# A change to a kernel

A Trainium2 kernel in raw Bass. Each change is traced through the code before it is run; then its result is given, and at the end why.

## The inputs

From the reference program:

~~~python
kernel_name = 'mk_vit_tower_d2_tok_img256_r4_b7e58d'
~~~

The reference program's inputs, by name, type and shape:

~~~text
x: float32 [8, 3, 128, 128]
L0_tok_Wp: float32 [768, 64]
L0_tok_bp: float32 [64]
L0_tok_W1: float32 [2, 64]
L0_tok_b1: float32 [64]
L0_tok_W2: float32 [64, 64]
L0_tok_b2: float32 [64]
L0_attn_gamma: float32 [64]
L0_attn_beta: float32 [64]
L0_attn_Wq: float32 [64, 256]
L0_attn_Wk: float32 [64, 256]
L0_attn_Wv: float32 [64, 256]
L0_attn_Wg: float32 [64, 256]
L0_attn_bg: float32 [256]
L0_attn_Wo: float32 [256, 64]
L0_attn_bo: float32 [64]
L0_ffn_Wr: float32 [64, 64]
L0_ffn_br: float32 [64]
L0_ffn_W1: float32 [64, 64, 128]
L0_ffn_b1: float32 [64, 128]
L0_ffn_W2: float32 [64, 128, 64]
L0_ffn_b2: float32 [64, 64]
L1_attn_W1: float32 [64, 64]
L1_attn_W2: float32 [64, 64]
L1_attn_bias: float32 [64]
L1_attn_memory_weights: float32 [41, 64]
L1_ffn_route_id: int32 [64]
L1_ffn_Wi: float32 [128, 64]
L1_ffn_bi: float32 [128]
L1_ffn_Wr: float32 [2, 16, 128, 128]
L1_ffn_br: float32 [2, 16, 128]
L1_ffn_Ws: float32 [2, 1, 128, 128]
L1_ffn_bs: float32 [2, 1, 128]
L1_ffn_Wo: float32 [64, 128]
L1_ffn_bo: float32 [64]
~~~

## The kernel

This version passes the check below. Parts that the changes do not touch are left out, as marked.

~~~python
from contextlib import ExitStack
import concourse.bass as bass
from concourse import mybir
F32 = mybir.dt.float32
F32R = mybir.dt.float32r
BF16 = mybir.dt.bfloat16
I32 = mybir.dt.int32
U32 = mybir.dt.uint32
ALU = mybir.AluOpType
ACT = mybir.ActivationFunctionType
AX = mybir.AxisListType
P = 128
B, CH, IMG, PATCH = 8, 3, 128, 16
NP = IMG // PATCH
T = NP * NP
N = B * T
J = N // P
TJ = T // J
D = 64
HEADS, HC = 8, 32
E, HID = 64, 128
TAPS = 40
PAIRS = TAPS // 2 + 1
NL, NE = 2, 16
EPS = 1e-5
SCALE = 1.0 / (HC ** 0.5) / (T ** 0.5)
POS = dict(grid=(3, N), pos_w1=(3, D))
EARLY = dict(ident=(P, P), fold=(P, D), pos_w2=(D + 2, D), gamma=(P, 1), beta=(P, 1),
             bg=(P, HEADS), expert_no=(P, E), off_head=(D, D), part_no=(P, 1), bo_row=(P, D))
LATE = dict(route=(P, T), wr=(D + 1, E), b1_t=(HID, E), b2e=(E, D), w2c=(P, D), mw_t=(P, PAIRS + 1), w1c=(D, D),
            bias_row=(P, D), wi_t=(D, HID), bi=(HID, 1), bs=(HID, NL), ws=(HID, NL * HID), br=(NE, NL * HID),
            wo2_t=(HID, D), bo2_row=(P, D))
KB = CH * PATCH * PATCH // P
Z_BANKS = (0, 2, 5, 7)
Y_BANKS = (3, 6, 4, 1)
QUAD = len(Z_BANKS)
RING = 6
LEAD = 4
HELD = QUAD * LEAD
QUAD_AFTER = (5, 7, 10, 12, 15, 18, 20, 23, 25, 28)
DVE_RELUS = (13, 15, 17, 19)
SUM_BANKS = (0, 2)
TURN_PAIR = 3
PE_PAIRS = 10
HALVES = (slice(0, N // 2), slice(N // 2, N))
EMB_BANKS, POS_BANK, X1_BANKS = (0, 1), 6, (6, 7)
X2_BANKS, X3_BANKS, X4_BANKS = (6, 7), (4, 7), (4, 5)
O_BANKS = (6, 7, 1, 0)
QKV_BANKS = (0, 1, 6, 7, 4, 5)
ATT_BANK = 3
VT_BANKS = (4, 5)
WO_BANK = 2
BR_BANKS = (6, 7)
TOK_BANKS, TAP_BANK, T4_BANKS = (2, 4), 3, (0, 2)
B2_TURN_BANK = 0
POS_W2_AT = sum(EARLY[n][1] for n in list(EARLY)[:list(EARLY).index("pos_w2")])
WI_AT = sum(LATE[n][1] for n in list(LATE)[:list(LATE).index("wi_t")])
TOKEN_BANKS = (1, 2, 3, 7)
HID_BANKS = (4, 6, 5, 0)
GROUPS = N // NP
CHUNK = GROUPS // J
PITCH = 40
OWN = 27
GATE_STEP = 4
WARM = dict(wait=6, patches=3, norm_0=6, turned_0=2, att_turned=1, norm_1=8,
            turned_1=2, norm_2=2, norm_3=2)
def build_tower(nc, I, out):
    with ExitStack() as ctx:
        def sb(name, shape, dt=F32):
            return ctx.enter_context(nc.sbuf_tensor(name, shape, dt))
        def sem(name):
            return ctx.enter_context(nc.semaphore(name))
        banks = ctx.enter_context(nc.psum_tensor("banks", [P, 8, 512], F32))
        bank = [banks[:, i, :] for i in range(8)]
        gates_dram = nc.dram_tensor("gates_dram", (E, N), F32, kind="Internal")
# ... lines 76 to 78 left out
        def part(tile, table, name, height=None):
            at = 0
            for n, (rows, cols) in table.items():
                if n == name:
                    return tile[0:height or rows, at:at + cols]
                at += cols
        ident = part(early, EARLY, "ident")
# ... lines 86 to 94 left out
        bo_row = part(early, EARLY, "bo_row")
# ... lines 96 to 99 left out
        w2c = part(late, LATE, "w2c")
        mw_t = part(late, LATE, "mw_t")
        w1c = part(late, LATE, "w1c")
        bias_row = part(late, LATE, "bias_row")
# ... lines 104 to 109 left out
        bo2_row = part(late, LATE, "bo2_row")
        wide = sb("wide", [P, 8 * N])
        patches = wide[:, 0:KB * N].rearrange("p (k n) -> p k n", k=KB)
        wp = sb("wp", [P, KB, D])
        zeros = sb("zeros", [P, N], BF16)
        pos_hid = sb("pos_hid", [D + 2, N])
        pos_w2 = wide[0:D + 2, 7 * N:7 * N + D]
        room = sb("room", [P, 5 * TJ * D])
        emb_half = room[:, 9 * N:10 * N]
        h0b = sb("h0b", [P, J, D])
        h1 = sb("h1", [P, J, D])
        h2b = sb("h2b", [P, J, D])
        h3b = sb("h3b", [P, J, D])
        h4 = sb("h4", [P, J, D])
        stats = sb("stats", [P, J, 6])
        mean_var = sb("mean_var", [P, J, 2])
# ... lines 126 to 129 left out
        centred = sb("centred", [P, J, D])
        xn = sb("xn", [P, J, D])
# ... lines 132 to 161 left out
        chosen = sb("chosen", [P, 2, J, E])
# ... lines 163 to 168 left out
        mw_rel = sb("mw_rel", [P, PAIRS])
        wc = sb("wc", [P, PE_PAIRS, D])
        x_taps = prod
        w_total = sb("w_total", [D, D])
        total_rep = chosen[0:D, 0, 0:2, :].rearrange("p j e -> p (j e)").rearrange("p (l b) -> p l b", b=B)
        xn_two = wide[:, 7 * N:8 * N].rearrange("p (j r d) -> p j r d", j=J, r=2)
        x_once = wide[0:D, 7 * N:8 * N].rearrange("p (b t) -> p b t", b=B)
        xp = sb("xp", [P, B + N])
        total = sb("total", [D, B])
# ... lines 178 to 197 left out
        routed = sem("routed")
        dma_w1 = [sem(f"dma_w1_{k}") for k in range(4)]
        zeroed = sem("zeroed")
# ... lines 201 to 206 left out
        emb_kept_dve = sem("emb_kept_dve")
        tok_made = sem("tok_made")
        var_ready = sem("var_ready")
        std_ready = sem("std_ready")
        x_norm = sem("x_norm")
        x1_turned = sem("x1_turned")
        mn_a = sem("mn_a")
# ... lines 214 to 225 left out
        att_turned = sem("att_turned")
# ... lines 227 to 230 left out
        x2_turned = sem("x2_turned")
# ... lines 232 to 245 left out
        c_kept = sem("c_kept")
# ... lines 247 to 253 left out
        logits_read = sem("logits_read")
        t3_made = sem("t3_made")
        x3_turned = sem("x3_turned")
        xp_first = sem("xp_first")
        xp_second = sem("xp_second")
        total_ready = sem("total_ready")
        total_kept = sem("total_kept")
        wc_ready = sem("wc_ready")
# ... lines 262 to 277 left out
        h_kept = sem("h_kept")
        h1_kept = sem("h1_kept")
        def routed_weights(g):
            for tile, n in ((w_own, OWN), (w_qkvg_old, 8), (w_mn_old, 1), (w_room, 6), (w_gexp_old, 4), (w_wo_old, 2), (w1_old, E // 4)):
                if g < n:
                    return tile[:, g, :, :]
                g -= n
        def groups(l, first, count):
            return spaced[l][:, first * PITCH:(first + count) * PITCH].rearrange("p (g c) -> p g c", c=PITCH)[:, :, 0:NP]
        def window(l, g):
            first = g * PITCH - g % 4 * NP
            return spaced[l][:, first:first + 32]
        def over(first):
            return banks[:, first:first + J, 0:D].rearrange("p (s j) d -> p s j d", s=2)
        def pairs(two):
            a, b = two
            return banks[:, a:b + 1:b - a, 0:2 * D].rearrange("p s (j d) -> p s j d", d=D)
        def by_two(tile):
            return tile[:, :, :].rearrange("p (s j) d -> p s j d", s=2)
        def expert_of(n):
            return n % 2 * E // 2 + n // 2
        def relus_by_dve(n):
            return sum(1 for k in DVE_RELUS if k < n)
# ... lines 301 to 332 left out
        def _(pool):
            steps = [0]
            def kept(ins):
                steps[0] += 1
                ins.then_inc(pool_step, 1)
                pool.wait_ge(pool_step, steps[0])
            filled = [0]
            def fill(tile, value):
                filled[0] += 1
                nc.gpsimd.memset(tile, value).then_inc(zeroed, 1)
                pool.wait_ge(zeroed, filled[0])
            fill(zeros[:, :], 0.0)
            fill(pos_hid[D:D + 2, :], 1.0)
            fill(eps[:, 0:1], EPS)
            fill(eps[:, 1:2], EPS * EPS)
            fill(x2_one[D:D + 1, :], 1.0)
            fill(mask_t[:, :], 0.0)
            nc.gpsimd.memset(spaced[1], 0.0).then_inc(spaced_clear, 1)
            pool.wait_ge(emb_made, 2)
            nc.gpsimd.memset(spaced[0], 0.0).then_inc(spaced_clear, 1)
            pool.wait_ge(dma["late"], 16)
            kept(nc.gpsimd.tensor_tensor(mw_rel[:, :], mw_t[:, 0:PAIRS], mw_t[:, PAIRS:PAIRS + 1].to_broadcast([P, PAIRS]), ALU.subtract))
            kept(nc.gpsimd.tensor_tensor(wc[:, :, :], mw_rel[:, 0:PE_PAIRS].unsqueeze(2).to_broadcast([P, PE_PAIRS, D]),
                                         w2c.unsqueeze(1).to_broadcast([P, PE_PAIRS, D]), ALU.mult))
            kept(nc.gpsimd.tensor_copy(wc[0:D, 0, :], w1c))
            nc.gpsimd.tensor_tensor(w_total[:, :], mw_t[0:D, PAIRS:PAIRS + 1].to_broadcast([D, D]), w2c[0:D],
                                    ALU.mult).then_inc(wc_ready, 1)
            pool.wait_ge(wc_ready, 1)
            pool.wait_ge(spaced_clear, NL)
            kept(nc.gpsimd.tensor_tensor(ws_t[:, :, :], ws.rearrange("p (l o) -> p l o", l=NL), ident.unsqueeze(1).to_broadcast([P, NL, P]), ALU.add))
            pool.wait_ge(dma["experts"], 16)
            for e in range(NE):
                nc.gpsimd.tensor_tensor(w_experts[:, :, e, :], w_experts[:, :, e, :], ws_t[:, :, :], ALU.add).then_inc(summed, 1)
            pool.wait_ge(summed, NE)
            in_own, in_attention = OWN, OWN + 21
            for g in range(GROUPS):
                if g == in_own:
                    pool.wait_ge(proj_made, 2 * 4)
                    pool.wait_ge(o_made, 2)
                    pool.wait_ge(h1_made, 1)
                elif g >= in_attention:
                    pool.wait_ge(h_made, 2 * (g - in_attention) + 2)
                y, b = g // B, g % B
                e = pool.value_load(route[0:1, b * NP + y:b * NP + y + 1], min_val=0, max_val=NE - 1)
                nc.gpsimd.tensor_copy(routed_weights(g), w_experts[:, :, bass.ds(e, 1), :].rearrange("h l e o -> h l (e o)")).then_inc(routed, 1)
        @block.scalar
        def _(act):
            A = nc.scalar.activation
            def root(n, scale, which):
                act.wait_ge(var_ready, J * (n + 1))
                A(std[:, :], mean_var[:, :, 1], ACT.Sqrt, bias=eps[:, which:which + 1], scale=scale).then_inc(std_ready, 1)
            def load_table(func, k):
                A(table_turn[:, k:k + 1], eps[:, 0:1], func).then_inc(table_step, 1)
            act.dma_start(pos_table[:, :], I["pos"]).then_inc(dma["pos"], 16)
            act.dma_start(pos_w2, I["early"][0:D + 2, POS_W2_AT:POS_W2_AT + D]).then_inc(dma["pos_w2"], 16)
            act.wait_ge(zeroed, 4)
            load_table(ACT.Sqrt, 0)
            act.wait_ge(pos_made, 1)
            A(pos_hid[0:D, :].rearrange("p (t b) -> p t b", b=B), bank[POS_BANK][0:D, 0:T].unsqueeze(2).to_broadcast([D, T, B]),
              ACT.Relu).then_inc(pos_relu, 1)
            act.wait_ge(emb_made, 1)
            A(emb_half[:, HALVES[0]], bank[EMB_BANKS[0]][:, HALVES[0]], ACT.Copy).then_inc(emb_kept, 1)
            root(0, 1.0 + EPS, 1)
            load_table(ACT.Exp, 1)
            act.wait_ge(x1_turned, 1)
            A(mn_t[:, 0, :], bank[X1_BANKS[0]][:, 0:P], ACT.Identity, bias=beta, scale=gamma).then_inc(mn_a, 1)
            for m, dst in enumerate((q4, k4, v4)):
                act.wait_ge(proj_made, 1 + 2 * m)
                A(dst[:, :, 0:4, :].rearrange("p l h b -> p h l b"),
                  bank[QKV_BANKS[2 * m]][:, :].rearrange("p (h l b) -> p h l b", h=4, b=B), ACT.Copy).then_inc(proj_act, 1)
            act.wait_ge(sm_bias_ready, 1)
            A(sm_exp[:, :], sm[:, :], ACT.Exp, bias=sm_bias[:, 0:1], scale=SCALE, accum_out=sm_sum[:, 0:1]).then_inc(sm_exp_ready, 1)
            act.wait_ge(vt_made, 1)
            A(vt[:, 0:4, :].rearrange("p l c -> p (l c)"), bank[VT_BANKS[0]][:, :], ACT.Copy).then_inc(vt_act, 1)
            act.wait_ge(x_norm, 2)
            for h in range(HEADS):
                act.wait_ge(proj_made, 7 + h // 4)
                A(gexp[:, h, :, :].rearrange("p l b -> p (l b)"), bank[O_BANKS[2 + h // 4]][:, (h % 4) * P:(h % 4 + 1) * P], ACT.Tanh,
                  bias=half_bg[:, h:h + 1], scale=0.5).then_inc(g_half, 1)
            act.wait_ge(table_step, 1)
            load_table(ACT.Sqrt, 0)
# ... lines 414 to 416 left out
            act.wait_ge(b2_made, 1)
            A(b2_t[:, :], bank[B2_TURN_BANK][:, 0:E // 2], ACT.Copy).then_inc(b2_kept, 1)
            act.wait_ge(x2_turned, 2)
            A(x2_two[:, HALVES[1]], bank[X2_BANKS[1]][:, HALVES[0]], ACT.Copy).then_inc(x2_copied, 1)
            act.wait_ge(table_step, 2)
            load_table(ACT.Exp, 1)
            for s in range(E):
                if s in DVE_RELUS:
                    continue
                if s == GATE_STEP:
                    act.wait_ge(gap_ready, 1)
                    A(gap_exp[:, :], gap[:, :], ACT.Exp).then_inc(gap_exp_ready, 1)
                act.wait_ge(h_made, s // 2 + 1)
                if s >= HELD:
                    act.wait_ge(out_made, (s - HELD) // 2 + 1)
                A(hb[:, s % HELD, :], bank[Z_BANKS[s % QUAD]][:, :], ACT.Relu, bias=b1_t[:, expert_of(s):expert_of(s) + 1]).then_inc(h_relu, 1)
            act.wait_ge(table_step, 3)
            load_table(ACT.Sqrt, 0)
            root(2, 1.0, 0)
            act.wait_ge(x3_turned, 1)
            A(xp[:, HALVES[0]], bank[X3_BANKS[0]][:, HALVES[0]], ACT.Copy).then_inc(xp_first, 1)
            act.wait_ge(xp_first, 1)
            act.wait_ge(xp_second, 1)
            act.wait_ge(wc_ready, 1)
            i = PE_PAIRS + 1
            A(x_taps[:, i % 2, 2 * i * B:N], xp[:, 0:N - 2 * i * B], ACT.Identity, scale=mw_rel[:, i:i + 1]).then_inc(tap_act, 1)
            for b in range(B):
                A(x_once[:, b, :], xp[0:D, b:N:B], ACT.Copy, accum_out=total[:, b:b + 1]).then_inc(total_ready, 1)
            act.wait_ge(total_ready, B)
            A(total_rep[:, :, :], total[:, :].unsqueeze(1).to_broadcast([D, TJ, B]), ACT.Copy).then_inc(total_kept, 1)
            def keep_bias(l):
                act.wait_ge(bias_made, l + 1)
                A(bias_t[:, l, :, :].rearrange("p c o -> p (c o)"), bank[BR_BANKS[l]][:, :], ACT.Copy).then_inc(bias_kept, 1)
            keep_bias(0)
            act.wait_ge(conv_made, 1)
            for cols in HALVES:
                A(half[:, cols], bank[TAP_BANK][:, cols], ACT.Copy).then_inc(conv_kept, 1)
            root(3, 1.0, 0)
            keep_bias(1)
            act.wait_ge(x4_turned, 1)
            A(x4_t[:, 0:P].rearrange("p (y b x) -> p y b x", b=B, x=NP),
              bank[X4_BANKS[0]][:, P:2 * P].rearrange("p (y x b) -> p y b x", b=B, x=NP), ACT.Copy).then_inc(x4_kept, 1)
            act.wait_ge(spaced_clear, NL)
            for n in range(NL * J):
                l, c = n // J, n % J
# ... lines 462 to 464 left out
                A(groups(l, CHUNK * c, CHUNK), bank[HID_BANKS[c]][:, 0:P].rearrange("p (g x) -> p g x", x=NP), ACT.Relu,
                  bias=bi[:, 0:1] if l == 0 else bs[:, l - 1:l]).then_inc(ffn_relu, 1)
            for c in range(J - 1):
                act.wait_ge(ffn_made, J * NL + c + 1)
                A(ffn_out[:, c * P:(c + 1) * P].rearrange("p (y x b) -> p y b x", b=B, x=NP),
                  bank[HID_BANKS[c]][:, 0:P].rearrange("p (y b x) -> p y b x", b=B, x=NP), ACT.Relu,
                  bias=bs[:, NL - 1:NL]).then_inc(ffn_relu, 1)
        @block.vector
        def _(dve):
            V = nc.vector
            steps = [0]
            def count(ins):
                steps[0] += 1
                ins.then_inc(dve_step, 1)
            def settle():
                dve.wait_ge(dve_step, steps[0])
            def kept(ins):
                count(ins)
                settle()
            def keep(n, src, bias, dst):
                V.tensor_tensor(by_two(dst), src, bias.unsqueeze(1).unsqueeze(1).to_broadcast([P, 2, 2, D]), ALU.add).then_inc(h_kept, 1)
            def layer_norm(n, src, made, steps_of):
                for j in range(J):
                    if j % 2 == 0:
                        dve.wait_ge(made, steps_of[j // 2])
                    count(V.bn_stats(stats[:, j, :], src[:, j // 2, j % 2, :]))
                settle()
                for j in range(J):
                    V.bn_aggr(mean_var[:, j, :], stats[:, j, :]).then_inc(var_ready, 1)
                dve.wait_ge(var_ready, J * (n + 1))
                kept(V.tensor_tensor(by_two(centred), src, by_two(mean_var)[:, :, :, 0:1].to_broadcast([P, 2, 2, D]), ALU.subtract))
                dve.wait_ge(std_ready, n + 1)
                kept(V.reciprocal(rstd[:, :], std[:, :]))
                for s in range(2):
                    js = slice(2 * s, 2 * s + 2)
                    if n == 1:
                        V.tensor_tensor(xn_two[:, js, :, :], centred[:, js, :].unsqueeze(2).to_broadcast([P, 2, 2, D]),
                                        rstd[:, js].unsqueeze(2).unsqueeze(3).to_broadcast([P, 2, 2, D]), ALU.mult).then_inc(x_norm, 1)
                    else:
                        V.tensor_tensor(xn[:, js, :], centred[:, js, :], rstd[:, js].unsqueeze(2).to_broadcast([P, 2, D]), ALU.mult).then_inc(x_norm, 1)
            dve.wait_ge(dma["early"], 16)
            kept(V.tensor_scalar(half_bg[:, :], bg, 0.5, None, ALU.mult))
            dve.wait_ge(emb_made, 2)
            V.tensor_copy(emb_half[:, HALVES[1]], bank[EMB_BANKS[1]][:, HALVES[0]]).then_inc(emb_kept_dve, 1)
            layer_norm(0, pairs(TOK_BANKS), tok_made, (1, 2))
            keep(0, pairs(TOK_BANKS), bo_row, h0b)
            dve.wait_ge(x1_turned, 2)
            V.tensor_scalar(mn_t[:, 1, :], bank[X1_BANKS[1]][:, 0:P], gamma, beta, ALU.mult, ALU.add).then_inc(mn_dve, 1)
            for m, dst in enumerate((q4, k4, v4)):
                dve.wait_ge(proj_made, 2 + 2 * m)
                V.tensor_copy(dst[:, :, 4:8, :].rearrange("p l h b -> p h l b"),
                              bank[QKV_BANKS[2 * m + 1]][:, :].rearrange("p (h l b) -> p h l b", h=4, b=B)).then_inc(proj_dve, 1)
# ... lines 517 to 522 left out
            kept(V.reciprocal(sm_rec[:, :], sm_sum[:, :]))
            V.tensor_scalar(att[:, :, :], sm_exp[:, :].unsqueeze(1).to_broadcast([D, 2, D]), sm_rec[:, 0:1], None, ALU.mult).then_inc(att_ready, 1)
            dve.wait_ge(vt_made, 2)
            V.tensor_copy(vt[:, 4:8, :].rearrange("p l c -> p (l c)"), bank[VT_BANKS[1]][:, :]).then_inc(vt_dve, 1)
            dve.wait_ge(att_turned, 1)
            V.tensor_scalar(att_t[:, :], bank[ATT_BANK][:, D:2 * D], 0.5, None, ALU.mult).then_inc(att_t_ready, 1)
            dve.wait_ge(g_half, HEADS)
# ... lines 530 to 548 left out
            settle()
            V.tensor_tensor(gap[:, :], top8[:, :, 1], top8[:, :, 0], ALU.subtract).then_inc(gap_ready, 1)
            for j in range(J):
                V.max_index(top_i[:, j, :], top8[:, j, :], bank[Y_BANKS[TURN_PAIR]][:, j * E:(j + 1) * E]).then_inc(logits_read, 1)
# ... lines 553 to 560 left out
            kept(V.tensor_tensor(chosen[:, :, :, :], chosen[:, :, :, :], gate[:, :, :].unsqueeze(3).to_broadcast([P, 2, J, E]), ALU.mult))
            V.tensor_tensor(comb[:, :, :], chosen[:, 0, :, :], chosen[:, 1, :, :], ALU.add).then_inc(comb_ready, 1)
            dve.wait_ge(c_turned, 1)
            V.tensor_copy(c_t[:, :], bank[Y_BANKS[TURN_PAIR]][0:D, :]).then_inc(c_kept, 1)
            dve.wait_ge(dma["late"], 16)
            kept(V.tensor_copy(route_f[:, :, :], route.rearrange("p (b y) -> p y b", b=B)))
            dve.wait_ge(zeroed, 6)
            V.tensor_scalar(mask_t[0:NE, :].rearrange("p (y b x) -> p y b x", b=B, x=NP),
                            route_f[0:NE, :, :].unsqueeze(3).to_broadcast([NE, NP, B, NP]), part_no, None, ALU.is_equal).then_inc(mask_ready, 1)
            for n in DVE_RELUS:
                dve.wait_ge(h_made, n // 2 + 1)
# ... lines 572 to 576 left out
            for i in range(E // 2 - 1):
# ... lines 578 to 589 left out
                else:
                    dve.wait_ge(acc_ready, i)
                    for cols in HALVES:
                        V.tensor_tensor(half[:, cols], half[:, cols], prod[:, i % 2, cols], ALU.add).then_inc(acc_ready, 1)
            i, u = E // 2 - 1, (E // 2 - 1) % RING
            dve.wait_ge(out_made, i + 1)
            dve.wait_ge(dma_gates[u], (i // RING + 1) * 32)
            for cols in HALVES:
                V.scalar_tensor_tensor(prod[:, 1, cols], bank[Y_BANKS[i % QUAD]][:, cols], b2_t[:, i:i + 1], gates_sb[:, u, cols], ALU.add, ALU.mult).then_inc(prod_ready, 1)
            layer_norm(2, pairs(SUM_BANKS), t3_made, (1, 2))
            keep(2, pairs(SUM_BANKS), bias_row, h2b)
            dve.wait_ge(x3_turned, 2)
            V.tensor_copy(xp[:, HALVES[1]], bank[X3_BANKS[1]][:, HALVES[0]]).then_inc(xp_second, 1)
            dve.wait_ge(wc_ready, 1)
            dve.wait_ge(xp_first, 1)
            dve.wait_ge(xp_second, 1)
            for i in range(PE_PAIRS, PAIRS):
                rows, lag, r = P if i < PAIRS - 1 else D, 2 * i * B, i % 2
                sums = x_taps[0:rows, r, lag:N]
                if i == PE_PAIRS:
                    V.tensor_scalar(sums, xp[0:rows, 0:N - lag], mw_rel[0:rows, i:i + 1], None, ALU.mult).then_inc(taps_ready, 1)
                elif i > PE_PAIRS + 1:
                    if i == PE_PAIRS + 3:
# ... lines 613 to 615 left out
                    V.scalar_tensor_tensor(sums, xp[0:rows, 0:N - lag], mw_rel[0:rows, i:i + 1], sums, ALU.mult,
                                           ALU.add).then_inc(taps_ready, 1)
            layer_norm(3, pairs(T4_BANKS), t4_made, (1, 2))
            keep(3, pairs(T4_BANKS), bo2_row, h3b)
            dve.wait_ge(x4_turned, 2)
            V.tensor_copy(x4_t[:, P:2 * P].rearrange("p (y b x) -> p y b x", b=B, x=NP),
                          bank[X4_BANKS[1]][:, P:2 * P].rearrange("p (y x b) -> p y b x", b=B, x=NP)).then_inc(x4_kept_dve, 1)
            dve.wait_ge(spaced_clear, NL)
            for c in (1, 3):
                dve.wait_ge(ffn_made, c + 1)
                V.tensor_scalar(groups(0, CHUNK * c, CHUNK), bank[HID_BANKS[c]][:, 0:P].rearrange("p (g x) -> p g x", x=NP), bi[:, 0:1], 0.0,
                                ALU.add, ALU.max).then_inc(ffn_relu_dve, 1)
            dve.wait_ge(bias_kept, NL)
            for l in range(NL):
                for c in range(J):
                    dve.wait_ge(token_made, J * l + c + 1)
                    V.tensor_tensor(ffn_t[:, c, :], bank[TOKEN_BANKS[c]][:, 0:HID], bias_t[:, l, c, :], ALU.add).then_inc(token_kept, 1)
            def add_out(c):
                dve.wait_ge(t5_made, c + 1)
                V.tensor_tensor(h4[:, c, :], bank[TOKEN_BANKS[c]][:, 0:D], h3b[:, c, :], ALU.add).then_inc(h4_ready, 1)
            add_out(0)
            add_out(1)
            c = J - 1
            dve.wait_ge(ffn_made, J * (NL + 1))
            V.tensor_scalar(ffn_out[:, c * P:(c + 1) * P].rearrange("p (y x b) -> p y b x", b=B, x=NP),
                            bank[HID_BANKS[c]][:, 0:P].rearrange("p (y b x) -> p y b x", b=B, x=NP), bs[:, NL - 1:NL], 0.0, ALU.add,
# ... lines 642 to 645 left out
        def _(pe):
            mm = nc.tensor.matmul
            def keep_warm(n, b=5):
                for _ in range(n):
                    mm(bank[b][:, :], zeros[:, 0:P], zeros[:, :], start=True, stop=True)
            def turn(n, banks, made, copies):
                for j in range(J):
                    if j % 2 == 0:
                        pe.wait_ge(x_norm, 2 * n + j // 2 + 1)
                    for r in range(copies):
                        last = mm(bank[banks[j // 2]][r * D:(r + 1) * D, j % 2 * P:(j % 2 + 1) * P], xn[:, j, :], ident, start=True, stop=True)
                    if j % 2 == 1:
                        last.then_inc(made, 1)
            pe.wait_ge(zeroed, 1)
            keep_warm(WARM["wait"])
            pe.wait_ge(dma["pos"], 16)
            mm(bank[POS_BANK][0:D, 0:T], pos_w1, grid.rearrange("p (t b) -> p t b", b=B)[:, :, 0], start=True, stop=True).then_inc(pos_made, 1)
            keep_warm(WARM["patches"])
            pe.wait_ge(dma["pos_w2"], 16)
            pe.wait_ge(zeroed, 2)
            pe.wait_ge(pos_relu, 1)
            for c, cols in enumerate(HALVES):
                mm(bank[EMB_BANKS[c]][0:D, HALVES[0]], pos_w2, pos_hid[:, cols], start=True, stop=False)
            pe.wait_ge(dma["wp"], 16)
            for k in range(0, KB, 2):
                pe.wait_ge(dma_x[k // 2], 16)
                for c, cols in enumerate(HALVES):
                    for r in range(2):
                        last = mm(bank[EMB_BANKS[c]][r * D:(r + 1) * D, HALVES[0]], wp[:, k + r, :], patches[:, k + r, cols],
                                  start=(k == 0 and r == 1), stop=(k == KB - 2))
                    if k == KB - 2:
                        last.then_inc(emb_made, 1)
            pe.wait_ge(dma["early"], 16)
# ... lines 679 to 684 left out
                last = mm(dst, emb_half[:, j * P:(j + 1) * P], fold, start=True, stop=True)
                if j % 2 == 1:
                    last.then_inc(tok_made, 1)
            pe.wait_ge(zeroed, 5)
            keep_warm(WARM["norm_0"])
            for q in range(2):
                pe.wait_ge(x_norm, q + 1)
                nc.tensor.transpose(bank[X1_BANKS[q]][:, 0:P], xn[:, 2 * q:2 * q + 2, :].rearrange("p r d -> p (r d)"),
                                    ident).then_inc(x1_turned, 1)
            def project(m, banks_of):
                for h in range(HEADS):
                    for q in range(2):
                        moved = mn_t[:, q, :] if m != 2 else mn_t[:, q, :].rearrange("p (r k b) -> p k r b", r=2, b=B)
                        last = mm(bank[banks_of[h // 4]][q * D:(q + 1) * D, (h % 4) * P:(h % 4 + 1) * P],
                                  w_qkvg[:, m, h, :], moved, start=True, stop=True)
                    if h % 4 == 3:
                        last.then_inc(proj_made, 1)
# ... lines 702 to 705 left out
            project(0, QKV_BANKS[0:2])
            pe.wait_ge(h_kept, 1)
            project(1, QKV_BANKS[2:4])
            project(2, QKV_BANKS[4:6])
# ... lines 710 to 741 left out
            def open_with(two, kept_h):
                for s in range(2):
                    mm(bank[two[s]][:, 0:2 * D], ident, kept_h[:, 2 * s:2 * s + 2, :].rearrange("p j d -> p (j d)"), start=True, stop=False)
            pe.wait_ge(h_kept, 1)
            for j in range(J):
                mm(bank[WO_BANK + j][:, 0:D], ident, h0b[:, j, :], start=True, stop=False)
# ... lines 748 to 757 left out
                last = mm(bank[B2_TURN_BANK][r * D:(r + 1) * D, 0:E // 2], b2e, ident[0:E, r * E // 2:(r + 1) * E // 2], start=True, stop=True)
            last.then_inc(b2_made, 1)
            keep_warm(WARM["norm_1"], 1)
            for j in range(J):
                if j % 2 == 0:
                    pe.wait_ge(x_norm, 2 + j // 2 + 1)
                last = nc.tensor.transpose(bank[X2_BANKS[j // 2]][:, j % 2 * P:(j % 2 + 1) * P], xn_two[:, j, :, :].rearrange("p r d -> p (r d)"), ident)
                if j % 2 == 1:
                    last.then_inc(x2_turned, 1)
            pe.wait_ge(dma_w1[0], 32)
            keep_warm(WARM["turned_1"], 1)
            pe.wait_ge(h1_kept, 1)
            pe.wait_ge(x2_copied_dve, 1)
            pe.wait_ge(x2_copied, 1)
            def hidden_ready(n):
                pe.wait_ge(h_relu, n - relus_by_dve(n))
                if relus_by_dve(n):
                    pe.wait_ge(h_relu_dve, relus_by_dve(n))
            def first_pair(i):
                if i % 8 == 0 and i:
                    pe.wait_ge(dma_w1[i // 8], 32)
                if i >= 2:
                    hidden_ready(2 * i - QUAD + 2)
                for r in range(2):
                    rows = slice(r * D, (r + 1) * D)
                    last = mm(bank[Z_BANKS[(2 * i + r) % QUAD]][:, :], w1_two[rows, i, :], x2_two[rows, :], start=True, stop=True)
                last.then_inc(h_made, 1)
            def first_layer(q):
                first_pair(2 * q)
                first_pair(2 * q + 1)
            def second_layer(i):
                hidden_ready(2 * i + 2)
                if i >= QUAD:
                    pe.wait_ge(prod_ready, i - QUAD + 1)
                for k in range(2):
                    last = mm(bank[Y_BANKS[i % QUAD]][k * D:(k + 1) * D, :], w2e[:, k * E // 2 + i, :], hb[:, (2 * i + k) % HELD, :],
                              start=True, stop=True)
                last.then_inc(out_made, 1)
# ... lines 796 to 822 left out
            open_with(SUM_BANKS, h1)
            def fold_rows(two, src, halves, counts, made=None):
                for j in range(J):
                    if j % 2 == 0:
                        pe.wait_ge(halves, counts[j // 2])
                    last = mm(bank[two[j // 2]][:, j % 2 * D:(j % 2 + 1) * D], src[:, j * P:(j + 1) * P], fold, start=False, stop=made is not None and j % 2 == 1)
                    if made is not None and j % 2 == 1:
                        last.then_inc(made, 1)
            def bias_rows(l):
                for c in range(J):
                    last = mm(bank[BR_BANKS[l]][:, c * P:(c + 1) * P], mask_t[:, c * P:(c + 1) * P], br[:, l, :], start=True, stop=True)
                last.then_inc(bias_made, 1)
            fold_rows(SUM_BANKS, half, acc_ready, (E // 2 - 1, E // 2))
            fold_rows(SUM_BANKS, prod[:, 1, :], prod_ready, (E // 2, E // 2 + 1), t3_made)
            pe.wait_ge(mask_ready, 1)
            bias_rows(0)
            keep_warm(WARM["norm_2"])
            for s in range(2):
                pe.wait_ge(x_norm, 2 * 2 + s + 1)
                top, low = bank[X3_BANKS[s]][0:D, :], bank[X3_BANKS[s]][D:P, :]
                mm(top[:, 0:P], xn[:, 2 * s, :], ident, start=True, stop=True)
                mm(low[:, B:B + P], xn[:, 2 * s, :], ident, start=True, stop=True)
                if s == 0:
                    mm(low[:, 0:B], zeros[:, 0:D], zeros[:, 0:B], start=True, stop=True)
                    mm(bank[X3_BANKS[1]][D:P, 0:B], xn[:, 1, :], ident[:, P - B:P], start=True, stop=True)
                mm(top[:, P:2 * P], xn[:, 2 * s + 1, :], ident, start=True, stop=True)
                mm(low[:, B + P:2 * P], xn[:, 2 * s + 1, :], ident[:, 0:P - B], start=True, stop=True).then_inc(x3_turned, 1)
            pe.wait_ge(h_kept, 2)
            open_with(T4_BANKS, h2b)
            pe.wait_ge(wc_ready, 1)
            pe.wait_ge(xp_first, 1)
            pe.wait_ge(xp_second, 1)
            for i in range(PE_PAIRS):
                r, lag = i % 2, 2 * i * B
                if i == 1:
                    mm(bank[TAP_BANK][D:P, 0:lag], zeros[:, 0:D], zeros[:, 0:lag], start=True, stop=False)
                mm(bank[TAP_BANK][r * D:(r + 1) * D, lag:N], wc[:, i, :], xp[:, 0:N - lag], start=(i == 0), stop=False)
            pe.wait_ge(taps_ready, PAIRS - PE_PAIRS - 1)
            for i in (PE_PAIRS, PE_PAIRS + 1):
                r, lag = i % 2, 2 * i * B
                last = mm(bank[TAP_BANK][r * D:(r + 1) * D, lag:N], w2c, x_taps[:, r, lag:N], start=False, stop=True)
            last.then_inc(conv_made, 1)
            pe.wait_ge(total_kept, 1)
            for s in range(2):
                mm(bank[T4_BANKS[s]][:, 0:2 * D], total_rep[:, :, :].rearrange("p l b -> p (l b)"), w_total[:, :].unsqueeze(1).to_broadcast([D, 2, D]),
                   start=False, stop=False)
            fold_rows(T4_BANKS, half, conv_kept, (1, 2), t4_made)
            bias_rows(1)
            keep_warm(WARM["norm_3"], TAP_BANK)
            pe.wait_ge(dma["wi"], 16)
            for s in range(2):
                pe.wait_ge(x_norm, 2 * 3 + s + 1)
                nc.tensor.transpose(bank[X4_BANKS[s]][:, P:2 * P], xn[:, 2 * s:2 * s + 2, :].rearrange("p r d -> p (r d)"), ident).then_inc(x4_turned, 1)
            for s in range(2):
                if s == 1:
                    pe.wait_ge(h_kept, 3)
                pe.wait_ge(x4_kept if s == 0 else x4_kept_dve, 1)
                for r in range(2):
                    mm(bank[HID_BANKS[2 * s + r]][:, 0:P], wi_two[r * D:(r + 1) * D, :], x4_t[r * D:(r + 1) * D, s * P:(s + 1) * P],
                       start=True, stop=True).then_inc(ffn_made, 1)
            def turn_back(n):
                c = n % J
                pe.wait_ge(token_kept, n + 1)
                nc.tensor.transpose(bank[HID_BANKS[c]][:, 0:P], ffn_t[:, c, :], ident).then_inc(ffn_made, 1)
            def relu_ready(n):
                l, c = n // J, n % J
                if l == 0 and c % 2 == 1:
                    pe.wait_ge(ffn_relu_dve, c // 2 + 1)
                else:
                    pe.wait_ge(ffn_relu, c // 2 + 1 if l == 0 else n - J // 2 + 1)
            def by_group(n):
                l, c = n // J, n % J
                if l == 0:
                    pe.wait_ge(routed, CHUNK * (c + 1))
                relu_ready(n)
                for k in range(4):
                    for t in range(4):
                        g = CHUNK * c + 4 * t + k
                        last = mm(bank[TOKEN_BANKS[c]][32 * t:32 * t + 32, 0:HID], window(l, g), routed_weights(g)[:, l, :], start=(k == 0), stop=(k == 3))
                last.then_inc(token_made, 1)
            def project_out(c):
                if c < J - 1:
                    pe.wait_ge(ffn_relu, NL * J - J // 2 + c + 1)
                else:
                    pe.wait_ge(ffn_relu_dve, J // 2 + 1)
                mm(bank[TOKEN_BANKS[c]][:, 0:D], ffn_out[:, c * P:(c + 1) * P], wo2_t, start=True, stop=True).then_inc(t5_made, 1)
            for n in range(NL * J):
                by_group(n)
                if n >= 1:
                    turn_back(n - 1)
            project_out(0)
            project_out(1)
            turn_back(NL * J - 1)
            project_out(2)
            project_out(3)
def table(names, rows, height=P):
    import numpy as np
    wide = np.zeros((height, sum(c for _, c in names.values())), np.float32)
    at = 0
    for name, (r, c) in names.items():
        wide[0:r, at:at + c] = rows[name]
        at += c
    return wide
def laid_out(x, w):
    import numpy as np
    def twice(a):
        return np.concatenate([a, a])
    def every_row(a, r=P):
        return np.broadcast_to(a.reshape(1, -1), (r, a.size))
    head = np.arange(D) // B
    t = np.arange(N) // B
    last = np.float32(NP - 1)
# ... lines 935 to 971 left out
    patches = x.reshape(B, CH, NP, PATCH, NP, PATCH).transpose(1, 3, 5, 2, 4, 0).reshape(KB, P, N)
    return dict(
        pos=table(POS, c, 3), early=table(EARLY, c), late=table(LATE, c),
        patches=patches.transpose(1, 0, 2), wp=w["L0_tok_Wp"].reshape(KB, P, D).transpose(1, 0, 2),
# ... lines 976 to 978 left out
def kernel(**inputs):
# ... lines 980 to 986 left out
    for name, a in laid_out(inputs.pop("x"), inputs).items():
        a = _np.ascontiguousarray(a)
        arrays[f"in_{name}"] = a
        aps[name] = nc.dram_tensor(f"in_{name}", a.shape, _mybir.dt.from_np(a.dtype), kind="ExternalInput").ap()
    out = nc.dram_tensor("out", (P, J, D), F32, kind="ExternalOutput").ap()
# ... lines 992 to 995 left out
~~~

## The check

Each version is built for the chip and then run in the instruction-level simulator with its race detector on. The run must end, and the outputs must be finite and agree with the reference within bounds. A version can fail by a data race, a semaphore race, a deadlock, NaN or inf, wrong values, a read of memory that it has not written, or a refusal by the build. The simulator fills memory that was never written with NaN and refuses most reads of bytes that still belong to an earlier tile.

## Change 1, to the kernel above

~~~diff
--- before.py
+++ after.py
@@ -62,7 +62,7 @@
 PITCH = 40
 OWN = 27
 GATE_STEP = 4
-WARM = dict(wait=6, patches=3, norm_0=6, turned_0=2, att_turned=1, norm_1=8,
+WARM = dict(wait=6, patches=4, norm_0=6, turned_0=2, att_turned=1, norm_1=8,
             turned_1=2, norm_2=2, norm_3=2)
 def build_tower(nc, I, out):
     with ExitStack() as ctx:
@@ -169,8 +169,8 @@
         mw_rel = sb("mw_rel", [P, PAIRS])
         wc = sb("wc", [P, PE_PAIRS, D])
         x_taps = prod
-        w_total = sb("w_total", [D, D])
-        total_rep = chosen[0:D, 0, 0:2, :].rearrange("p j e -> p (j e)").rearrange("p (l b) -> p l b", b=B)
+        w_total = sb("w_total", [D + 1, D])
+        total_rep = chosen[0:D + 1, 0, 0:2, :].rearrange("p j e -> p (j e)").rearrange("p (l b) -> p l b", b=B)
         xn_two = wide[:, 7 * N:8 * N].rearrange("p (j r d) -> p j r d", j=J, r=2)
         x_once = wide[0:D, 7 * N:8 * N].rearrange("p (b t) -> p b t", b=B)
         xp = sb("xp", [P, B + N])
@@ -207,6 +207,9 @@
         emb_kept_dve = sem("emb_kept_dve")
         tok_made = sem("tok_made")
         var_ready = sem("var_ready")
+        centred_ready = sem("centred_ready")
+        h2_kept = sem("h2_kept")
+        row_ready = sem("row_ready")
         std_ready = sem("std_ready")
         x_norm = sem("x_norm")
         x1_turned = sem("x1_turned")
@@ -254,8 +257,8 @@
         logits_read = sem("logits_read")
         t3_made = sem("t3_made")
         x3_turned = sem("x3_turned")
-        xp_first = sem("xp_first")
-        xp_second = sem("xp_second")
+        xp_top = sem("xp_top")
+        xp_low = sem("xp_low")
         total_ready = sem("total_ready")
         total_kept = sem("total_kept")
         wc_ready = sem("wc_ready")
@@ -347,6 +350,7 @@
             fill(eps[:, 1:2], EPS * EPS)
             fill(x2_one[D:D + 1, :], 1.0)
             fill(mask_t[:, :], 0.0)
+            fill(xp[D:P, 0:B], 0.0)
             nc.gpsimd.memset(spaced[1], 0.0).then_inc(spaced_clear, 1)
             pool.wait_ge(emb_made, 2)
             nc.gpsimd.memset(spaced[0], 0.0).then_inc(spaced_clear, 1)
@@ -355,7 +359,8 @@
             kept(nc.gpsimd.tensor_tensor(wc[:, :, :], mw_rel[:, 0:PE_PAIRS].unsqueeze(2).to_broadcast([P, PE_PAIRS, D]),
                                          w2c.unsqueeze(1).to_broadcast([P, PE_PAIRS, D]), ALU.mult))
             kept(nc.gpsimd.tensor_copy(wc[0:D, 0, :], w1c))
-            nc.gpsimd.tensor_tensor(w_total[:, :], mw_t[0:D, PAIRS:PAIRS + 1].to_broadcast([D, D]), w2c[0:D],
+            kept(nc.gpsimd.tensor_copy(w_total[D:D + 1, :], bias_row[D:D + 1, :]))
+            nc.gpsimd.tensor_tensor(w_total[0:D, :], mw_t[0:D, PAIRS:PAIRS + 1].to_broadcast([D, D]), w2c[0:D],
                                     ALU.mult).then_inc(wc_ready, 1)
             pool.wait_ge(wc_ready, 1)
             pool.wait_ge(spaced_clear, NL)
@@ -370,7 +375,12 @@
                     pool.wait_ge(proj_made, 2 * 4)
                     pool.wait_ge(o_made, 2)
                     pool.wait_ge(h1_made, 1)
-                elif g >= in_attention:
+                elif g == in_attention:
+                    pool.wait_ge(c_kept, 1)
+                    pool.wait_ge(routed, g)
+                    nc.gpsimd.memset(total_rep[D:D + 1, :, :], 1.0).then_inc(row_ready, 1)
+                    pool.wait_ge(row_ready, 1)
+                if g >= in_attention:
                     pool.wait_ge(h_made, 2 * (g - in_attention) + 2)
                 y, b = g // B, g % B
                 e = pool.value_load(route[0:1, b * NP + y:b * NP + y + 1], min_val=0, max_val=NE - 1)
@@ -393,9 +403,9 @@
             act.wait_ge(emb_made, 1)
             A(emb_half[:, HALVES[0]], bank[EMB_BANKS[0]][:, HALVES[0]], ACT.Copy).then_inc(emb_kept, 1)
             root(0, 1.0 + EPS, 1)
-            load_table(ACT.Exp, 1)
             act.wait_ge(x1_turned, 1)
             A(mn_t[:, 0, :], bank[X1_BANKS[0]][:, 0:P], ACT.Identity, bias=beta, scale=gamma).then_inc(mn_a, 1)
+            load_table(ACT.Exp, 1)
             for m, dst in enumerate((q4, k4, v4)):
                 act.wait_ge(proj_made, 1 + 2 * m)
                 A(dst[:, :, 0:4, :].rearrange("p l h b -> p h l b"),
@@ -433,17 +443,20 @@
             act.wait_ge(table_step, 3)
             load_table(ACT.Sqrt, 0)
             root(2, 1.0, 0)
-            act.wait_ge(x3_turned, 1)
-            A(xp[:, HALVES[0]], bank[X3_BANKS[0]][:, HALVES[0]], ACT.Copy).then_inc(xp_first, 1)
-            act.wait_ge(xp_first, 1)
-            act.wait_ge(xp_second, 1)
+            act.wait_ge(centred_ready, 3)
+            A(by_two(h2b), pairs(SUM_BANKS), ACT.Copy).then_inc(h2_kept, 1)
+            for s in range(2):
+                act.wait_ge(x3_turned, s + 1)
+                A(xp[0:D, HALVES[s]], bank[X3_BANKS[s]][0:D, HALVES[0]], ACT.Copy).then_inc(xp_top, 1)
+            act.wait_ge(xp_top, 2)
+            act.wait_ge(xp_low, 2)
             act.wait_ge(wc_ready, 1)
             i = PE_PAIRS + 1
             A(x_taps[:, i % 2, 2 * i * B:N], xp[:, 0:N - 2 * i * B], ACT.Identity, scale=mw_rel[:, i:i + 1]).then_inc(tap_act, 1)
             for b in range(B):
                 A(x_once[:, b, :], xp[0:D, b:N:B], ACT.Copy, accum_out=total[:, b:b + 1]).then_inc(total_ready, 1)
             act.wait_ge(total_ready, B)
-            A(total_rep[:, :, :], total[:, :].unsqueeze(1).to_broadcast([D, TJ, B]), ACT.Copy).then_inc(total_kept, 1)
+            A(total_rep[0:D, :, :], total[:, :].unsqueeze(1).to_broadcast([D, TJ, B]), ACT.Copy).then_inc(total_kept, 1)
             def keep_bias(l):
                 act.wait_ge(bias_made, l + 1)
                 A(bias_t[:, l, :, :].rearrange("p c o -> p (c o)"), bank[BR_BANKS[l]][:, :], ACT.Copy).then_inc(bias_kept, 1)
@@ -481,7 +494,7 @@
             def kept(ins):
                 count(ins)
                 settle()
-            def keep(n, src, bias, dst):
+            def keep(src, bias, dst):
                 V.tensor_tensor(by_two(dst), src, bias.unsqueeze(1).unsqueeze(1).to_broadcast([P, 2, 2, D]), ALU.add).then_inc(h_kept, 1)
             def layer_norm(n, src, made, steps_of):
                 for j in range(J):
@@ -492,12 +505,13 @@
                 for j in range(J):
                     V.bn_aggr(mean_var[:, j, :], stats[:, j, :]).then_inc(var_ready, 1)
                 dve.wait_ge(var_ready, J * (n + 1))
-                kept(V.tensor_tensor(by_two(centred), src, by_two(mean_var)[:, :, :, 0:1].to_broadcast([P, 2, 2, D]), ALU.subtract))
+                V.tensor_tensor(by_two(centred), src, by_two(mean_var)[:, :, :, 0:1].to_broadcast([P, 2, 2, D]), ALU.subtract).then_inc(centred_ready, 1)
+                dve.wait_ge(centred_ready, n + 1)
                 dve.wait_ge(std_ready, n + 1)
                 kept(V.reciprocal(rstd[:, :], std[:, :]))
                 for s in range(2):
                     js = slice(2 * s, 2 * s + 2)
-                    if n == 1:
+                    if n in (1, 2):
                         V.tensor_tensor(xn_two[:, js, :, :], centred[:, js, :].unsqueeze(2).to_broadcast([P, 2, 2, D]),
                                         rstd[:, js].unsqueeze(2).unsqueeze(3).to_broadcast([P, 2, 2, D]), ALU.mult).then_inc(x_norm, 1)
                     else:
@@ -507,9 +521,9 @@
             dve.wait_ge(emb_made, 2)
             V.tensor_copy(emb_half[:, HALVES[1]], bank[EMB_BANKS[1]][:, HALVES[0]]).then_inc(emb_kept_dve, 1)
             layer_norm(0, pairs(TOK_BANKS), tok_made, (1, 2))
-            keep(0, pairs(TOK_BANKS), bo_row, h0b)
             dve.wait_ge(x1_turned, 2)
             V.tensor_scalar(mn_t[:, 1, :], bank[X1_BANKS[1]][:, 0:P], gamma, beta, ALU.mult, ALU.add).then_inc(mn_dve, 1)
+            keep(pairs(TOK_BANKS), bo_row, h0b)
             for m, dst in enumerate((q4, k4, v4)):
                 dve.wait_ge(proj_made, 2 + 2 * m)
                 V.tensor_copy(dst[:, :, 4:8, :].rearrange("p l h b -> p h l b"),
@@ -564,7 +578,7 @@
             V.tensor_copy(c_t[:, :], bank[Y_BANKS[TURN_PAIR]][0:D, :]).then_inc(c_kept, 1)
             dve.wait_ge(dma["late"], 16)
             kept(V.tensor_copy(route_f[:, :, :], route.rearrange("p (b y) -> p y b", b=B)))
-            dve.wait_ge(zeroed, 6)
+            dve.wait_ge(zeroed, 7)
             V.tensor_scalar(mask_t[0:NE, :].rearrange("p (y b x) -> p y b x", b=B, x=NP),
                             route_f[0:NE, :, :].unsqueeze(3).to_broadcast([NE, NP, B, NP]), part_no, None, ALU.is_equal).then_inc(mask_ready, 1)
             for n in DVE_RELUS:
@@ -597,12 +611,12 @@
             for cols in HALVES:
                 V.scalar_tensor_tensor(prod[:, 1, cols], bank[Y_BANKS[i % QUAD]][:, cols], b2_t[:, i:i + 1], gates_sb[:, u, cols], ALU.add, ALU.mult).then_inc(prod_ready, 1)
             layer_norm(2, pairs(SUM_BANKS), t3_made, (1, 2))
-            keep(2, pairs(SUM_BANKS), bias_row, h2b)
-            dve.wait_ge(x3_turned, 2)
-            V.tensor_copy(xp[:, HALVES[1]], bank[X3_BANKS[1]][:, HALVES[0]]).then_inc(xp_second, 1)
+            for s in range(2):
+                dve.wait_ge(x3_turned, s + 1)
+                V.tensor_copy(xp[D:P, B + s * 2 * P:B + (s + 1) * 2 * P], bank[X3_BANKS[s]][D:P, HALVES[0]]).then_inc(xp_low, 1)
             dve.wait_ge(wc_ready, 1)
-            dve.wait_ge(xp_first, 1)
-            dve.wait_ge(xp_second, 1)
+            dve.wait_ge(xp_low, 2)
+            dve.wait_ge(xp_top, 2)
             for i in range(PE_PAIRS, PAIRS):
                 rows, lag, r = P if i < PAIRS - 1 else D, 2 * i * B, i % 2
                 sums = x_taps[0:rows, r, lag:N]
@@ -616,7 +630,7 @@
                     V.scalar_tensor_tensor(sums, xp[0:rows, 0:N - lag], mw_rel[0:rows, i:i + 1], sums, ALU.mult,
                                            ALU.add).then_inc(taps_ready, 1)
             layer_norm(3, pairs(T4_BANKS), t4_made, (1, 2))
-            keep(3, pairs(T4_BANKS), bo2_row, h3b)
+            keep(pairs(T4_BANKS), bo2_row, h3b)
             dve.wait_ge(x4_turned, 2)
             V.tensor_copy(x4_t[:, P:2 * P].rearrange("p (y b x) -> p y b x", b=B, x=NP),
                           bank[X4_BANKS[1]][:, P:2 * P].rearrange("p (y x b) -> p y b x", b=B, x=NP)).then_inc(x4_kept_dve, 1)
@@ -656,6 +670,13 @@
                         last = mm(bank[banks[j // 2]][r * D:(r + 1) * D, j % 2 * P:(j % 2 + 1) * P], xn[:, j, :], ident, start=True, stop=True)
                     if j % 2 == 1:
                         last.then_inc(made, 1)
+            def turn_twice(n, banks_of, made):
+                for j in range(J):
+                    if j % 2 == 0:
+                        pe.wait_ge(x_norm, 2 * n + j // 2 + 1)
+                    last = nc.tensor.transpose(bank[banks_of[j // 2]][:, j % 2 * P:(j % 2 + 1) * P], xn_two[:, j, :, :].rearrange("p r d -> p (r d)"), ident)
+                    if j % 2 == 1:
+                        last.then_inc(made, 1)
             pe.wait_ge(zeroed, 1)
             keep_warm(WARM["wait"])
             pe.wait_ge(dma["pos"], 16)
@@ -665,14 +686,14 @@
             pe.wait_ge(zeroed, 2)
             pe.wait_ge(pos_relu, 1)
             for c, cols in enumerate(HALVES):
-                mm(bank[EMB_BANKS[c]][0:D, HALVES[0]], pos_w2, pos_hid[:, cols], start=True, stop=False)
+                mm(bank[EMB_BANKS[c]][c * D:(c + 1) * D, HALVES[0]], pos_w2, pos_hid[:, cols], start=True, stop=False)
             pe.wait_ge(dma["wp"], 16)
             for k in range(0, KB, 2):
                 pe.wait_ge(dma_x[k // 2], 16)
                 for c, cols in enumerate(HALVES):
                     for r in range(2):
                         last = mm(bank[EMB_BANKS[c]][r * D:(r + 1) * D, HALVES[0]], wp[:, k + r, :], patches[:, k + r, cols],
-                                  start=(k == 0 and r == 1), stop=(k == KB - 2))
+                                  start=(k == 0 and r != c), stop=(k == KB - 2))
                     if k == KB - 2:
                         last.then_inc(emb_made, 1)
             pe.wait_ge(dma["early"], 16)
@@ -685,7 +706,7 @@
                 last = mm(dst, emb_half[:, j * P:(j + 1) * P], fold, start=True, stop=True)
                 if j % 2 == 1:
                     last.then_inc(tok_made, 1)
-            pe.wait_ge(zeroed, 5)
+            pe.wait_ge(zeroed, 7)
             keep_warm(WARM["norm_0"])
             for q in range(2):
                 pe.wait_ge(x_norm, q + 1)
@@ -758,12 +779,7 @@
                 last = mm(bank[B2_TURN_BANK][r * D:(r + 1) * D, 0:E // 2], b2e, ident[0:E, r * E // 2:(r + 1) * E // 2], start=True, stop=True)
             last.then_inc(b2_made, 1)
             keep_warm(WARM["norm_1"], 1)
-            for j in range(J):
-                if j % 2 == 0:
-                    pe.wait_ge(x_norm, 2 + j // 2 + 1)
-                last = nc.tensor.transpose(bank[X2_BANKS[j // 2]][:, j % 2 * P:(j % 2 + 1) * P], xn_two[:, j, :, :].rearrange("p r d -> p (r d)"), ident)
-                if j % 2 == 1:
-                    last.then_inc(x2_turned, 1)
+            turn_twice(1, X2_BANKS, x2_turned)
             pe.wait_ge(dma_w1[0], 32)
             keep_warm(WARM["turned_1"], 1)
             pe.wait_ge(h1_kept, 1)
@@ -837,21 +853,13 @@
             pe.wait_ge(mask_ready, 1)
             bias_rows(0)
             keep_warm(WARM["norm_2"])
-            for s in range(2):
-                pe.wait_ge(x_norm, 2 * 2 + s + 1)
-                top, low = bank[X3_BANKS[s]][0:D, :], bank[X3_BANKS[s]][D:P, :]
-                mm(top[:, 0:P], xn[:, 2 * s, :], ident, start=True, stop=True)
-                mm(low[:, B:B + P], xn[:, 2 * s, :], ident, start=True, stop=True)
-                if s == 0:
-                    mm(low[:, 0:B], zeros[:, 0:D], zeros[:, 0:B], start=True, stop=True)
-                    mm(bank[X3_BANKS[1]][D:P, 0:B], xn[:, 1, :], ident[:, P - B:P], start=True, stop=True)
-                mm(top[:, P:2 * P], xn[:, 2 * s + 1, :], ident, start=True, stop=True)
-                mm(low[:, B + P:2 * P], xn[:, 2 * s + 1, :], ident[:, 0:P - B], start=True, stop=True).then_inc(x3_turned, 1)
-            pe.wait_ge(h_kept, 2)
+            turn_twice(2, X3_BANKS, x3_turned)
+            pe.wait_ge(row_ready, 1)
+            pe.wait_ge(h2_kept, 1)
             open_with(T4_BANKS, h2b)
             pe.wait_ge(wc_ready, 1)
-            pe.wait_ge(xp_first, 1)
-            pe.wait_ge(xp_second, 1)
+            pe.wait_ge(xp_low, 2)
+            pe.wait_ge(xp_top, 2)
             for i in range(PE_PAIRS):
                 r, lag = i % 2, 2 * i * B
                 if i == 1:
@@ -864,7 +872,7 @@
             last.then_inc(conv_made, 1)
             pe.wait_ge(total_kept, 1)
             for s in range(2):
-                mm(bank[T4_BANKS[s]][:, 0:2 * D], total_rep[:, :, :].rearrange("p l b -> p (l b)"), w_total[:, :].unsqueeze(1).to_broadcast([D, 2, D]),
+                mm(bank[T4_BANKS[s]][:, 0:2 * D], total_rep[:, :, :].rearrange("p l b -> p (l b)"), w_total[:, :].unsqueeze(1).to_broadcast([D + 1, 2, D]),
                    start=False, stop=False)
             fold_rows(T4_BANKS, half, conv_kept, (1, 2), t4_made)
             bias_rows(1)
@@ -875,7 +883,7 @@
                 nc.tensor.transpose(bank[X4_BANKS[s]][:, P:2 * P], xn[:, 2 * s:2 * s + 2, :].rearrange("p r d -> p (r d)"), ident).then_inc(x4_turned, 1)
             for s in range(2):
                 if s == 1:
-                    pe.wait_ge(h_kept, 3)
+                    pe.wait_ge(h_kept, 2)
                 pe.wait_ge(x4_kept if s == 0 else x4_kept_dve, 1)
                 for r in range(2):
                     mm(bank[HID_BANKS[2 * s + r]][:, 0:P], wi_two[r * D:(r + 1) * D, :], x4_t[r * D:(r + 1) * D, s * P:(s + 1) * P],
@@ -906,10 +914,14 @@
                 else:
                     pe.wait_ge(ffn_relu_dve, J // 2 + 1)
                 mm(bank[TOKEN_BANKS[c]][:, 0:D], ffn_out[:, c * P:(c + 1) * P], wo2_t, start=True, stop=True).then_inc(t5_made, 1)
-            for n in range(NL * J):
+            by_group(0)
+            by_group(1)
+            for n in range(2, NL * J, 2):
                 by_group(n)
-                if n >= 1:
-                    turn_back(n - 1)
+                turn_back(n - 2)
+                turn_back(n - 1)
+                by_group(n + 1)
+            turn_back(NL * J - 2)
             project_out(0)
             project_out(1)
             turn_back(NL * J - 1)
~~~

### Trace

1. The hunks, in order.
 - `WARM`: `patches` 3 to 4, one more matmul into bank 5.
 - `w_total` becomes `[D + 1, D]`; `total_rep` is viewed on 65 rows of `chosen`.
 - Semaphores: `centred_ready`, `h2_kept`, `row_ready` added; `xp_first`/`xp_second` become `xp_top`/`xp_low`.
 - Pool: seventh fill, `xp[D:P, 0:B]`; copy of `bias_row` row 64 into `w_total`; at g == 48 a memset of `total_rep` row 64.
 - ACT: Exp load moved after `mn_t`; a copy of SUM_BANKS to `h2b`; two top-half copies to `xp`; `total_rep[0:D]`.
 - DVE: `keep` loses `n`; centring counts on `centred_ready`; n = 2 writes `xn_two`; `keep` 0 moved; `keep` 2 removed; two low-half copies; `zeroed` 7.
 - PE: `turn_twice`; position matmul at rows c*64, new start flags; `zeroed` 7; X3 turned by transposes; waits changed; K = 65 total matmul; `h_kept` 3 to 2; last loop reordered.

2. Embedding flags. For c = 0, the position matmul starts rows 0:64 of bank 0, and at k = 0 only r = 1 starts (`r != c`). For c = 1 it starts rows 64:128 of bank 1, and r = 0 starts rows 0:64. Does one start clear the other's bits? The Trainium skill's PSUM page limits the clear to the quadrants written, and 0:64 and 64:128 are different quadrants. `fold` then adds both halves of every column, so the row half chosen for the position term does not matter. The sum is the same.

3. Fills. Order: `zeros` 1, `pos_hid` 2, `eps` 3 and 4, `x2_one` 5, `mask_t` 6, `xp` 7. Every wait still reaches its fill. Columns 0:8 of the low rows are read by taps on PE, ACT and DVE. DVE waits `zeroed` 7 before the mask, long before its `xp_low` increments; ACT and PE read `xp` after `xp_low` 2, and PE has waited 7 itself. Those eight columns are written and ordered.

4. Bias row. `w_total[64:65]` is copied under `kept`, then rows 0:64 are written with `wc_ready`, so `wc_ready` 1 covers both. The view is `chosen[0:65, 0, 0:2, :]`, 2*64 = 128 columns = 16*8. Is `chosen` still being read when Pool sets row 64? The last visible reader is the `comb` add with `comb_ready`; `c_turned` then `c_kept` follow, and Pool waits `c_kept` 1. PE's wait for `comb_ready` is in left-out lines. `routed, g` waits for 48, exactly groups 0 to 47. ACT later writes only rows 0:64. PE waits `row_ready` and `total_kept`. Operands are 65 rows by 128 and 65 by (2, 64), both from partition 0. The product adds 1*bias to each of 128 columns' worth of tokens, which replaces the bias formerly in `h2b`. `bias_row` has 128 rows in `LATE`; its contents are in left-out lines.

5. Can Pool's new wait hang? `c_kept` needs routing on DVE and one PE turn; PE waits on `routed` only in `by_group`. After the memset, g = 48 still waits `h_made` 2 by the `if`. PE's `row_ready` wait comes after the expert layers, so `h_made` and `c_kept` are met by then. No cycle forms.

6. Start of attention. `keep` 0 reads banks 2 and 4 after `mn_dve` now. Could PE overwrite these after `mn_dve` alone? Project 0 writes banks 0 and 1; `pe.wait_ge(h_kept, 1)` stands before project 1 (6, 7) and project 2 (4, 5). The four lines before project 0 are left out. The Exp load keeps its place in the `table_step` count: first Sqrt is 1, Exp is 2. Identity under the Sqrt set is a filler function present in every set.

7. Layer norm. Centring increments `centred_ready` and DVE waits n+1, the job `kept` did. Counts are 1, 2, 3, 4, with n = 1 called in left-out lines. ACT waits 3, after DVE's bn_stats and centring of banks 0 and 2; DVE does not read those banks again before the next layer norm, so ACT's read collides with nobody. PE writes T4_BANKS (0, 2) only after `h2_kept`. The removed `h_kept` 2 wait is thereby replaced.

8. `h_kept` now counts keep 0 and keep 3: values 1 and 2. The old waits 1, 2, 3 matched exactly keeps 0, 2 and 3, so no hidden `keep(1, ...)` call with the old signature fits the counts. The last wait of 2 is right.

9. `xn_two` at n = 2 covers `wide[:, 7N:8N]`, also `x_once`. Its earlier transposes ended before `x2_turned`; `x_once` is written after `xp_top` 2, hence after `x3_turned` 2. PE waits `x_norm` 5 and 6 in `turn_twice(2, ...)`, matching two increments per norm; with n = 1 it waits 3 and 4, as the removed block did. Whether some view other than `pos_w2` (rows 0:66 of its first columns) holds rows 64:128 of this range is in left-out lines.

10. `xp`. Each transpose of (r d) gives rows 0:64 and 64:128 equal. Low copies: s = 0 writes columns 8:264, s = 1 writes 264:520 of a 520-wide tile. Top copies: 0:256, 256:512. Old content was the same shift by 8, including columns 256:264 from token block 1. All readers stop at column N - lag, 512 at most. Each consumer waits both counters at 2.

11. ACT reads bank 4 rows 0:64 while DVE reads rows 64:128 of the same bank; likewise bank 7. Is this a bank conflict? The Trainium skill, PSUM page, reports that two engines on different quadrants of one bank run clean and that collisions are per bank and quadrant. Quadrants 0-1 against 2-3 do not meet. PE writes bank 7 while bank 4 is read: separate banks. `bias_rows(1)` writes bank 7 after both `xp` counters are waited.

12. Tail order: G0 G1, G2 T0 T1 G3, G4 T2 T3 G5, G6 T4 T5 G7, T6, out 0, out 1, T7, out 2, out 3. Turn n brings `ffn_made` to 5+n.
 - G4 waits `ffn_relu` 3, from ACT after T0. G5 needs T1, G6 needs T2, G7 needs T3; all are issued earlier.
 - Bank reuse: G4 overwrites token bank 1 after T0 waited `token_kept` 1; G5, G6, G7 follow T1, T2, T3 likewise. Those turns also precede DVE's rewrite of `ffn_t` slots.
 - T0 overwrites HID bank 4 after G0 waited its relu; T3 comes after G3; T4 after G4's wait of 3; T5 after G5; T6 and T7 after G6 and G7.
 - G3 writes bank 7, the bias bank. T0's `token_kept` 1 lies behind DVE's `bias_kept` 2. G2, now before T0, writes bank 3, last read for `conv_kept` 2, already waited in `fold_rows`.
 - out 0 needs `ffn_relu` 7 from T4, out 2 needs 9 from T6. DVE's `ffn_made` 12 is T7, after `add_out` 0 and 1, whose projections precede T7. No wait is stranded.

13. Space: no SBUF tile grows in bytes per partition; three more semaphores are small against the 256 on the core, of which some are reserved, though the total cannot be formed.

14. Weighing: no printed line gives a failure. The riskiest new access is the simultaneous ACT and DVE read of one X3 bank, closed by the `[0:D]` and `[D:P]` slices lying in separate quadrants. The new `xn_two` write at n = 2 comes second, ordered by `x_norm` and `x3_turned`. The forecast is a pass.

Verdict before the run: it passes the check (chance of passing: 84 in 100).

### Result

The version passed the check. It also gave the right result on a Trainium2 chip.

## Why change 1 passed

A near version failed with a data race:

~~~text
RaceCondition: Serialization hazard (Pool instruction with Q7 core 4 writing SBUF partitions 64-79 then Pool instruction with Q7 core 0 writing SBUF partitions 64-79): the earlier instruction is Pool instruction #84 and engine Pool is only synchronized with Pool instructions through #36 when the current instruction issues; two Q7 cores both reading, or both writing, the same 16 SBUF partitions at the same time can corrupt data and hang the Pool engine (seen on trn2 hardware). Make the Pool engine wait for the earlier instruction's completion before it issues the current one.
Earlier instruction:
[cut]
~~~

From that version to this one:

~~~diff
--- before.py
+++ after.py
@@ -378,5 +378,7 @@
                 elif g == in_attention:
                     pool.wait_ge(c_kept, 1)
+                    pool.wait_ge(routed, g)
                     nc.gpsimd.memset(total_rep[D:D + 1, :, :], 1.0).then_inc(row_ready, 1)
+                    pool.wait_ge(row_ready, 1)
                 if g >= in_attention:
                     pool.wait_ge(h_made, 2 * (g - in_attention) + 2)
~~~

The risky place is the new Pool memset at `g == in_attention`. It writes `total_rep[D:D + 1, :, :]`, which starts at partition 64. The cores of a Pool compute instruction are counted from the operand's start partition, so core 0 writes partitions 64-79 there. The `routed_weights` copies start at partition 0, so core 4 serves 64-79 in them. Two different cores would write the same 16 partitions if a copy were still running.

`pool.wait_ge(routed, g)` holds the memset until all 48 earlier copies (27 + 21) have completed. `pool.wait_ge(row_ready, 1)` then holds the next copy until the memset has completed. The near version had neither line. Its message names a Pool write by core 4 followed by one by core 0, with Pool synchronized only through #36 while #84 was outstanding. The difference is 48, which fits the 48 copies after the `summed` wait; that #84 is the last of them is likely. The missing second wait alone was not run. The rule comes from the message; the skill pages support it only in that consecutive Pool instructions are no barrier between Q7 cores.

The change's other new partition-64 writes on Pool, `fill(xp[D:P, 0:B], 0.0)` and the `w_total[D:D + 1, :]` copy, are followed by their own waits.

The trace in hindsight. The forecast was right. Step 4 came nearest: it noted "`routed, g` waits for 48, exactly groups 0 to 47", but used it only beside the question of who still reads `chosen`. No step named the Q7 core overlap at partition 64, and the `row_ready` wait on Pool itself was never discussed, so the deciding risk stayed unclosed. Step 4 rested on left-out lines for the contents of `bias_row` and PE's `comb_ready` wait, step 6 for four lines before project 0, step 9 for other views of `wide`. The chip result supports step 11 on different quadrants of one bank, and the simulator pass raises no objection to the left-out orderings.

To carry over. When a Pool instruction whose operand starts at another partition is put among Pool instructions starting at 0, check that Pool waits for completion both before it and after it, because different Q7 cores may then touch the same 16 partitions.
